# A change to a kernel

A Trainium2 kernel in raw Bass. Each change is traced through the code before it is run; then its result is given, and at the end why.

## The inputs

From the reference program:

~~~python
kernel_name = 'mk_gps_d2_gnn_r16_1be55d'
~~~

The reference program's inputs, by name, type and shape:

~~~text
x: float32 [625, 768]
src: int32 [10000]
dst: int32 [10000]
edge_type_8: int32 [10000]
L0_gnn_W1: float32 [8, 768, 768]
L0_gnn_root1: float32 [768, 768]
L0_gnn_b1: float32 [768]
L0_gnn_W2: float32 [8, 768, 768]
L0_gnn_root2: float32 [768, 768]
L0_gnn_b2: float32 [768]
L0_mix_W_qkv: float32 [768, 2304]
L0_mix_b_qkv: float32 [2304]
L0_mix_W_proj: float32 [768, 768]
L0_mix_b_proj: float32 [768]
L0_mix_random_features: float32 [256, 64]
L0_ffn_Wg: float32 [768, 8]
L0_ffn_bg: float32 [8]
L0_ffn_W1: float32 [8, 768, 192]
L0_ffn_b1: float32 [8, 192]
L0_ffn_W2: float32 [8, 192, 384]
L0_ffn_b2: float32 [8, 384]
L0_ffn_W3: float32 [8, 384, 768]
L0_ffn_b3: float32 [8, 768]
L1_gnn_W1: float32 [768, 1024]
L1_gnn_a_src1: float32 [4, 256]
L1_gnn_a_dst1: float32 [4, 256]
L1_gnn_b1: float32 [1024]
L1_gnn_g1: float32 [1024]
L1_gnn_be1: float32 [1024]
L1_gnn_Wr1: float32 [768, 1024]
L1_gnn_br1: float32 [1024]
L1_gnn_W2: float32 [1024, 768]
L1_gnn_a_src2: float32 [1, 768]
L1_gnn_a_dst2: float32 [1, 768]
L1_gnn_b2: float32 [768]
L1_gnn_g2: float32 [768]
L1_gnn_be2: float32 [768]
L1_gnn_Wr2: float32 [1024, 768]
L1_gnn_br2: float32 [768]
L1_mix_w_qkv: float32 [768, 2304]
L1_mix_w_proj: float32 [768, 768]
L1_mix_ln_in_g: float32 [768]
L1_mix_ln_in_b: float32 [768]
L1_mix_ln_out_g: float32 [768]
L1_mix_ln_out_b: float32 [768]
L1_ffn_router_w: float32 [768, 8]
L1_ffn_router_b: float32 [8]
L1_ffn_w1: float32 [8, 768, 1152]
L1_ffn_b1: float32 [8, 1152]
L1_ffn_w2: float32 [8, 1152, 768]
L1_ffn_b2: float32 [8, 768]
~~~

## The kernel

This version passes the check below. Parts that the changes do not touch are left out, as marked.

~~~python
from contextlib import ExitStack
import concourse.bass as bass
from concourse import mybir
F32 = mybir.dt.float32
F32R = mybir.dt.float32r
I32 = mybir.dt.int32
I16 = mybir.dt.int16
U16 = mybir.dt.uint16
U32 = mybir.dt.uint32
BF16 = mybir.dt.bfloat16
ALU = mybir.AluOpType
ACT = mybir.ActivationFunctionType
AX = mybir.AxisListType
ds = bass.ds
P = 128
NODES = 625
TILES = 5
FULL = TILES - 1
LAST = NODES - FULL * P
COLS = TILES * P
HALF = COLS // 2
EDGES = 10000
EDGE_ROWS = 125
EDGE_COLS = EDGES // EDGE_ROWS
RELS = 8
DIM = 768
KD = DIM // P
# ... lines 28 to 31 left out
GROUPS = RELS * TILES
# ... lines 33 to 39 left out
EXPERTS = 8
# ... lines 41 to 48 left out
SLOT_ROWS = 2 * P
CHOSEN = 2
MORE = NODES * CHOSEN // (SLOT_ROWS + 1)
XSLOTS = EXPERTS + MORE
CHOICES = TILES * CHOSEN
RING = 4
GHEADS, GCOL = 4, 256
# ... lines 56 to 61 left out
    def __init__(self, first, i=0, per=0):
# ... lines 63 to 68 left out
        self.eng, self.sem, self.before, self.n = eng, sem, 0, 0
    def step(self, ins):
        ins.then_inc(self.sem, 1)
        self.n += 1
# ... lines 73 to 75 left out
        self.start, self.per = self.before + self.n, per
        self.before, self.n = self.start + per * i, 0
    def leave(self, times):
        assert self.n == self.per, (self.n, self.per)
        self.before, self.n = self.start + self.per * times, 0
def build(nc, a, out):
    with ExitStack() as ctx:
        def dram(name, shape, dt):
            return nc.dram_tensor(name, shape, dt, kind="Internal").ap()
        def sem(name):
            return ctx.enter_context(nc.semaphore(name))
        def sems(name, n):
            return [sem(f"{name}{k}") for k in range(n)]
        def allocator(stack):
            def one(name, shape, dt):
                return stack.enter_context(nc.sbuf_tensor(name, shape, dt))
            def pair(name, shape):
                return one(name + "_hi", shape, F32R), one(name + "_lo", shape, F32R)
            return one, pair
# ... lines 95 to 100 left out
        XT = keep2("xt", [P, KD, COLS])
        raw = [keep(f"weight_raw{s}", [P, UNIT], F32) for s in range(2)]
        W = [keep2(f"weight{s}", [P, UNIT]) for s in range(2)]
        ident = keep("ident", [P, P], F32)
# ... lines 105 to 113 left out
        ps = ctx.enter_context(nc.psum_tensor("banks", [P, 8, BANK], F32))
# ... lines 115 to 129 left out
        with ExitStack() as here:
            srt, _ = allocator(here)
# ... lines 132 to 168 left out
        with ExitStack() as here:
            aj, _ = allocator(here)
# ... lines 171 to 187 left out
        with ExitStack() as here:
            ma, _ = allocator(here)
# ... lines 190 to 198 left out
        with ExitStack() as here:
            cs, _ = allocator(here)
# ... lines 201 to 212 left out
        with ExitStack() as here:
            g1, g12 = allocator(here)
# ... lines 215 to 218 left out
        with ExitStack() as here:
            g2, g22 = allocator(here)
            XT_more = g22("xt_more", [P, GAT1 // P - KD, COLS])
# ... lines 222 to 224 left out
            diag = [bias_row[0][:, 0:COLS], g2("diag", [P, COLS], F32)]
        late.close()
        with ExitStack() as here:
# ... lines 228 to 236 stand in the diff
            others = fe("others", [P, TILES, EXPERTS], F32)
            top = [fe(f"top{k}", [P, TILES, 8], F32) for k in range(CHOSEN)]
            top_at = [fe(f"top_at{k}", [P, TILES, 8], U32) for k in range(CHOSEN)]
            chosen = fe("chosen", [P, TILES, CHOSEN], F32)
            is_chosen = fe("is_chosen", [P, TILES, CHOSEN, EXPERTS], F32)
# ... lines 242 to 246 left out
            gate_of = fe("gate_of", [P, TILES, CHOSEN, EXPERTS], F32)
            gate = fe("gate", [P, TILES, CHOSEN], F32)
            before_e = fe("before_e", [P, P], F32)
            restart_e = fe("restart_e", [P, EXPERTS, CHOICES], F32)
            ones_e = fe("ones_e", [P, EXPERTS], F32)
            in_tile = fe("in_tile", [P, EXPERTS, CHOICES], F32)
            through = fe("through", [P, EXPERTS, CHOICES], F32)
            rank_of = fe("rank_of", [P, CHOICES, EXPERTS], F32)
            rank_e = fe("rank_e", [P, CHOICES], F32)
# ... lines 256 to 260 left out
            more_of = fe("more_of", [P, CHOICES, EXPERTS], F32)
            spill = fe("spill", [P, CHOICES], F32)
            is_more = fe("is_more", [P, CHOICES], F32)
            first_at = fe("first_at", [P, CHOICES], F32)
            place_f = fe("place_f", [P, CHOICES], F32)
            place = fe("place", [P, CHOICES], I32)
            past_e = fe("past_e", [1, MORE, EXPERTS], F32)
# ... lines 268 to 279 stand in the diff
                out_b = allocator(first)[0]("out_b", [EXPERTS, DIM], F32)
            hT = fe2("hT", [P, HC1, SLOT_ROWS])
        raw_ready = sems("raw_ready", 2)
# ... lines 283 to 313 left out
        a_in = [sems(f"a_in{layer}_", 2) for layer in range(2)]
        a_ready = sems("a_ready", 2)
        cnt_full, cnt_used = sems("cnt_full", 2), sems("cnt_used", 2)
        agg_full, agg_val, agg_hi, agg_done = sems("agg_full", 2), sems("agg_val", 2), sems("agg_hi", 2), sems("agg_done", 2)
        tra_full, tra_used = sems("tra_full", 2), sems("tra_used", 2)
        ends = {e: sem(f"{e}_end") for e in ("pe", "act", "vec")}
# ... lines 320 to 325 stand in the diff
        comb_full = sem("comb_full")
        combT_ready = sem("combT_ready")
        in_b_full = sem("in_b_full")
# ... lines 329 to 334 left out
        slot_ready = [sems(f"slot_ready{n}_", 2) for n in range(2)]
        t_full = sems("t_full", 2)
        t_hi = sems("t_hi", 2)
        t_lo = sems("t_lo", 2)
        eraw_ready = [sems(f"eraw_ready{n}_", RING) for n in range(2)]
        e_hi = sems("e_hi", 2)
        e_lo = sems("e_lo", 2)
        e_used = sems("e_used", 2)
        h_full = sems("h_full", 2)
        h_act = sems("h_act", 2)
        h_lo = sems("h_lo", 2)
# ... lines 346 to 352 stand in the diff
        c_full, c_done = sem("c_full"), sem("c_done")
        gat_in = sems("gat_in", 2)
        late_in = sems("late_in", 2)
# ... lines 356 to 378 left out
        FFN_UNITS = [[(P, KD, HID0), (HP0, HC0, HID0B), (P, HB0, WCOL), (P, HB0, WCOL)],
                     [(P, KD, WCOL)] * 3 + [(P, HC1, YCOL1)] * 3]
        HIDDEN = [[(0, c * HP0, HP0, None, c, 0) for c in range(HC0)] + [(1, c * P, P, 0, HC0 + c, 1) for c in range(HB0)],
                  [(c // 3, c % 3 * P, P, None, c, 0) for c in range(HC1)]]
        OUTPUT = [(2, 2, WCOL, HB0, HC0), (3, 3, YCOL1, HC1, 0)]
        ROWS_AFTER = [0, 2]
# ... lines 385 to 391 stand in the diff
        out_rows = [x[:, :, :].rearrange("p k c -> p (k c)").bitcast(F32).rearrange("p (t d) -> p t d", t=TILES) for x in XT]
        LN_FFN, LN_IN1, LN_MIX_IN, LN_MIX_OUT, LN_GAT = [1, 7], 2, 3, 4, [5, 6]
        ROWS_0, ROWS_H, ROWS_FFN, ROWS_MIX_IN, ROWS_MIX_OUT, ROWS_H1 = 0, TILES, [2 * TILES, 6 * TILES], 3 * TILES, 4 * TILES, 5 * TILES
# ... lines 395 to 400 left out
        GAT = [(GHEADS, 1, KD), (1, DIM // GCOL, GAT1 // P)]
        FREE_A, FREE_B, FREE_C = 4, 2, 2
        FREE_AGG, FREE_TRA, FREE_CNT = 4, 2 * TILES, 2
        AGGS = 2 * KD
# ... lines 405 to 409 left out
        def mm3(pe, dst, s, m, start, stop, after=None):
            ins = pe.matmul(dst, s[0], m[0], start=start, stop=False)
            if after is not None:
                ins.then_inc(after, 1)
            pe.matmul(dst, s[0], m[1], start=False, stop=False)
            return pe.matmul(dst, s[1], m[0], start=False, stop=stop)
        def at(pair, *idx):
            return pair[0][idx], pair[1][idx]
        def unit_view(slot, k, n, rows=P):
# ... lines 419 to 421 left out
        def f32(ap):
            return ap.bitcast(F32)
# ... lines 424 to 429 left out
            for e in ends:
                eng.wait_ge(ends[e], n)
        def groups_of(kd):
# ... lines 433 to 438 stand in the diff
            with eng.Fori(0, XSLOTS // 2 - 1) as i:
                for b in range(2):
                    body(i, b, False)
            for b in range(2):
                body(XSLOTS // 2 - 1, b, b == 1)
        def cols_half(n):
            return slice((n % 2) * HALF, (n % 2 + 1) * HALF)
        def halves(ap):
            return ap.rearrange("p (h n) -> p h n", h=2)
        def wcols(c):
            return slice(c * WCOL, (c + 1) * WCOL)
        block = ctx.enter_context(nc.Block())
        @block.sync
        def _(sp):
# ... lines 453 to 461 left out
            def store():
                sp.dma_start(out[0:FULL * P, :].rearrange("(t p) d -> p t d", p=P), X[:, 0:FULL, :]).then_inc(stored, 16)
                sp.dma_start(out[FULL * P:NODES, :], X[0:LAST, FULL, :]).then_inc(stored, 16)
                sp.wait_ge(stored, 32)
            x = a["x"]
            sp.dma_start(X[:, 0:FULL, :], x[0:FULL * P, :].rearrange("(t p) d -> p t d", p=P)).then_inc(x_in, 16)
            sp.wait_ge(pad_zero, 1)
            sp.dma_start(X[0:LAST, FULL, :], x[FULL * P:NODES, :]).then_inc(x_in, 16)
# ... lines 470 to 544 left out
        def _(pool):
            def split(u, n, rows=P):
# ... lines 547 to 551 left out
                pool.tensor_tensor(hi, raw[s][0:rows, 0:n], zero_col[0:rows, :].broadcast_to([rows, n]), ALU.add).then_inc(hi_ready, 1)
# ... lines 553 to 558 left out
            pool.memset(X[:, FULL, :], 0.0).then_inc(pad_zero, 1)
            pool.memset(ident[:, :], 0.0).then_inc(consts, 1)
# ... lines 561 to 570 left out
            pool.iota(dst_iota[:, :], [[1, COLS]], base=0, channel_multiplier=0, allow_small_or_imprecise_dtypes=True).then_inc(consts, 1)
# ... lines 572 to 581 left out
            for j in range(PAIRS):
                for c in range(2):
                    split(Unit(U_MIX + 2 * j + c), KD * P * (2 - c))
                    while begun < min(EDGE_COLS, (2 * j + c + 1) * 8):
                        pool.indirect_dma_start(out=sorted_dram, out_offset=bass.IndirectOffsetOnAxis(ap=pos_i[:, begun:begun + 1], axis=0),
                                                in_=code_i[:, begun:begun + 1], in_offset=None).then_inc(scattered, 16)
# ... lines 588 to 593 left out
            def expert_splits(n):
# ... lines 595 to 597 left out
                pool.memset(restart_e[:, :, 1:CHOICES], 1.0).then_inc(consts, 1)
                pool.memset(restart_e[:, :, 0:1], 0.0).then_inc(consts, 1)
                pool.memset(before_e[:, :], 0.0).then_inc(consts, 1)
# ... lines 601 to 603 left out
                pool.sem_inc(e_lo[n], RING)
                units = FFN_UNITS[n]
                def low(i, b):
                    for c, (rows, k, cols) in enumerate(units):
                        s = (b * len(units) + c) % RING
                        hi, lo = at(W4[s], slice(0, rows), slice(0, k * cols))
# ... lines 610 to 613 left out
                for t in range(TILES):
                    rows = LAST if t == FULL else P
                    for k in range(CHOSEN):
                        j = t * CHOSEN + k
                        pool.indirect_dma_start(out=slot_rows_dram, out_offset=bass.IndirectOffsetOnAxis(ap=place[0:rows, j:j + 1], axis=0),
                                                in_=XE[0:rows, t, :], in_offset=None).then_inc(sent, 16)
                with pool.Fori(0, XSLOTS // 2) as i:
                    for b in range(2):
# ... lines 622 to 633 stand in the diff
            split_rest(U_MIX1, 4, 2, UNIT)
            split_rest(U_XL[0], GHEADS, 2, KD * GCOL)
            split_rest(U_XL[1], DIM // GCOL, 2, GAT1 // P * GCOL)
# ... lines 637 to 639 left out
        def _(act):
            def std_of(n):
                act.wait_ge(ln_var, TILES * (n + 1))
                act.activation(std[:, :], mv[:, :, 1], ACT.Sqrt, bias=eps_col[:, :]).then_inc(ln_std, 1)
            def transposes_hi(start, kd=KD):
                g = start
                for t in range(TILES):
                    for ks in groups_of(kd):
                        (into, k), n = chunk_of(ks[0]), len(ks)
# ... lines 649 to 658 left out
            act.dma_start(bias_row[0][:, :], a["L0_mix_b_qkv"][2 * DIM:3 * DIM].partition_broadcast(P)).then_inc(bias_in, 16)
            act.dma_start(bias_row[1][:, :], a["L0_mix_b_proj"].partition_broadcast(P)).then_inc(bias_in, 16)
# ... lines 661 to 664 left out
            act.dma_start(slot_rows_dram.rearrange("(s p) d -> p s d", p=P), zero_row[:, :].unsqueeze(1).broadcast_to([P, 2 * XSLOTS, DIM])).then_inc(cleared, 16)
# ... lines 666 to 670 left out
            with act.Fori(0, PAIRS) as j:
                for n in range(2):
                    act.wait_ge(A_full, 12 * j + 2 * n + 2)
                    act.activation(halves((qT, kT)[n][0][:, :]), ps[:, 2 * n:2 * n + 2, 0:HALF], ACT.Identity,
                                   bias=qk_bias[:, ds(n * KD + j, 1)]).then_inc(A_hi, 2)
# ... lines 676 to 679 left out
                for s in range(2):
# ... lines 681 to 686 left out
                    for n in range(2):
                        act.wait_ge(A_full, 12 * j + 4 * s + 2 * n + 6)
                        act.activation(halves(phi_qT[0][:, n, :]), ps[:, 2 * n:2 * n + 2, 0:HALF], ACT.Relu).then_inc(A_hi, 2)
# ... lines 690 to 696 left out
            act.dma_start(bias_row[0][:, :], a["L0_gnn_b1"].partition_broadcast(P)).then_inc(bias_in, 16)
            act.dma_start(bias_row[1][:, :], a["L0_gnn_b2"].partition_broadcast(P)).then_inc(bias_in, 16)
# ... lines 699 to 703 left out
            for layer in range(2):
# ... lines 705 to 708 left out
                act.sem_inc(a_ready[layer], FREE_BUF)
                with act.Fori(0, RELS // 2) as i:
                    for b in range(2):
# ... lines 712 to 714 left out
                        for n in range(AGGS):
                            act.wait_ge(agg_val[layer], FREE_AGG + AGGS * (2 * i + b) + n + 1)
                            act.activation(XT[0][:, n // 2, cols_half(n)], agg_f[n % 3][:, :], ACT.Copy).then_inc(agg_hi[layer], 1)
# ... lines 718 to 724 stand in the diff
                    act.dma_start(in_b_rows[m][0:EXPERTS * count, 0:width], src.rearrange("e (c p) -> (e c) p", p=width)).then_inc(gate_in, 16)
                std_of(LN_FFN[n])
                transposes_hi(TR_FFN[n])
                for m, (count, width) in enumerate(IN_B[n]):
                    act.wait_ge(in_b_full, 2 * n + m + 1)
                    act.activation(in_b[m][0:width, 0:EXPERTS * count], ps[0:width, 3 + m, 0:EXPERTS * count], ACT.Copy).then_inc(in_b_ready, 1)
# ... lines 731 to 737 stand in the diff
                def high(i, b, c):
                    u = (2 * i + b) * len(units) + c
                    s = (b * len(units) + c) % RING
# ... lines 741 to 747 left out
                def rows_hi(i, b):
                    for q in range(Q_T):
                        act.wait_ge(t_full[n], FREE_IN + 3 * (2 * i + b) + q + 1)
                        act.activation(XT[0][:, 2 * q:2 * q + 2, b * SLOT_ROWS:(b + 1) * SLOT_ROWS],
                                       ps[:, T_BANK + q, :].rearrange("p (k n) -> p k n", k=2), ACT.Copy).then_inc(t_hi[n], 1)
                def slot(i, b, last):
# ... lines 754 to 756 left out
                        rows_in(i + 1, b)
                    for v in range(len(units)):
                        for g, (unit, _, width, _, into, m) in enumerate(steps):
                            if unit != v:
                                continue
# ... lines 762 to 771 stand in the diff
                            high(i, b, v + AHEAD)
                    act.wait_ge(y_used[n], FREE_Y + 2 * OUTPUT[n][1] * (2 * i + b + 1))
                    act.dma_start(slot_at(slot_out_dram[n], i, b), y_rows[b][:, :, :]).then_inc(y_out[n][b], 16)
                for c in range(AHEAD):
                    high(0, 0, c)
                act.wait_ge(sent, 16 * CHOICES * (n + 1))
# ... lines 778 to 784 left out
            for t, name in ((in_gain, "ln_in_g"), (in_shift, "ln_in_b"), (out_gain, "ln_out_g"), (out_shift, "ln_out_b")):
                act.dma_start(t[:, :], a["L1_mix_" + name].partition_broadcast(P)).then_inc(mix_in, 16)
# ... lines 787 to 802 left out
            def gat(layer):
# ... lines 804 to 814 left out
                def weights_hi(g):
# ... lines 816 to 821 left out
                    act.activation(hi[:, FULL, :], ps[:, 5, 0:P], ACT.Copy).then_inc(pt_hi, 1)
                def exponentials(g):
                    act.wait_ge(e_ready, seen + g + 1)
                    act.activation(g_e[g % 2][:, :], g_e[g % 2][:, :], ACT.Exp, bias=g_neg[:, g % 2:g % 2 + 1]).then_inc(e_exp, 1)
# ... lines 826 to 837 left out
                for k, n in enumerate(("be", "br")):
                    act.dma_start(a_row[k][:, :], a[f"L1_gnn_{n}{layer + 1}"].partition_broadcast(P)).then_inc(late_in[layer], 16)
# ... lines 840 to 842 left out
            for k, n in enumerate(("L1_gnn_a_src1", "L1_gnn_a_dst1")):
                act.dma_start(a_row1[k][:, :], a[n].rearrange("h c -> (h c)").partition_broadcast(P)).then_inc(gat_in[0], 16)
            for n in row1:
                act.dma_start(row1[n][:, :], a[f"L1_gnn_{n}1"].partition_broadcast(P)).then_inc(gat_in[0], 16)
            gat(0)
            end_phase(act, "act", 11)
            for k, n in enumerate(("L1_gnn_a_src2", "L1_gnn_a_dst2")):
                act.dma_start(a_row2[k][:, :], a[n].rearrange("h c -> (h c)").partition_broadcast(P)).then_inc(gat_in[1], 16)
            act.dma_start(bias_row[0][:, :], a["L1_gnn_b2"].partition_broadcast(P)).then_inc(gat_in[1], 16)
            act.dma_start(bias_row[1][:, :], a["L1_gnn_g2"].partition_broadcast(P)).then_inc(gat_in[1], 16)
# ... lines 853 to 857 left out
        def _(vec):
# ... lines 859 to 888 left out
            def add_products(start, rows, bias=None, units=2, cols=WCOL):
                for j in range(units * TILES):
                    g = start + j
                    c, t = j // TILES, j % TILES
                    col = slice(c * cols, (c + 1) * cols)
                    vec.wait_ge(prod_full, g + 1)
                    vec.tensor_tensor(rows[:, t, col], ps[:, g % 8, 0:cols],
                                      rows[:, t, col] if bias is None else bias[:, col], ALU.add).then_inc(prod_used, 1)
# ... lines 897 to 929 left out
            every = [EDGE_ROWS, GROUPS, EDGE_COLS]
# ... lines 931 to 973 left out
            vec.sem_inc(A_done, FREE_A)
            vec.sem_inc(B_done, FREE_B)
            vec.sem_inc(C_done, FREE_C)
            with vec.Fori(0, PAIRS) as j:
# ... lines 978 to 982 left out
                for n in range(2):
# ... lines 984 to 986 left out
                    vec.tensor_tensor(v_f[:, t, :], ps[:, 4 + n, 0:w * P].rearrange("p (t d) -> p t d", t=w),
                                      bias_row[0][:, ds(j * P, P)].unsqueeze(1).broadcast_to([P, w, P]), ALU.add).then_inc(B_val, 1)
# ... lines 989 to 1009 left out
                vec.scalar_tensor_tensor(lo, ps[:, 6:8, 0:HALF], MIX0_SCALE, f32(hi), ALU.mult, ALU.subtract).then_inc(C_done, 2)
# ... lines 1011 to 1021 left out
            vec.sem_inc(slot_done, FREE_SUM)
            with vec.Fori(0, SLOTS // 2) as i:
# ... lines 1024 to 1030 left out
                for b in range(2):
# ... lines 1032 to 1035 left out
                    vec.tensor_tensor(block_of, block_of, ps[:, 2 * b:2 * b + 2, 0:HALF], ALU.add).then_inc(slot_done, 1)
# ... lines 1037 to 1043 left out
            for layer in range(2):
# ... lines 1045 to 1052 left out
                vec.sem_inc(cnt_used[layer], FREE_CNT)
                vec.sem_inc(agg_val[layer], FREE_AGG)
                vec.sem_inc(agg_done[layer], FREE_DONE)
                vec.sem_inc(tra_used[layer], FREE_TRA)
                with vec.Fori(0, RELS // 2) as i:
                    for b in range(2):
                        for n in range(2):
                            vec.wait_ge(cnt_full[layer], 4 * i + 2 * b + n + 1)
                            vec.tensor_scalar(cnt_m[:, n, :], ps[:, 6 + n, 0:HALF], 1.0, None, ALU.max).then_inc(cnt_used[layer], 1)
# ... lines 1062 to 1066 left out
                        for n in range(AGGS + 1):
                            if n < AGGS:
                                vec.wait_ge(agg_full[layer], FREE_BUF * AGGS + AGGS * (2 * i + b) + n + 1)
                                vec.wait_ge(agg_done[layer], AGGS * (2 * i + b) + n + 1)
                                vec.tensor_tensor(agg_f[n % 3][:, :], ps[:, n % 4, 0:HALF], inv[b][:, n % 2, :], ALU.mult).then_inc(agg_val[layer], 1)
                            if n > 0:
                                m = n - 1
                                vec.wait_ge(agg_hi[layer], AGGS * (2 * i + b) + m + 1)
                                vec.tensor_tensor(XT[1][:, m // 2, cols_half(m)], agg_f[m % 3][:, :], f32(XT[0][:, m // 2, cols_half(m)]),
# ... lines 1076 to 1083 left out
            def experts(n):
                normalise(LN_FFN[n], X, XE)
                transposes_lo(TR_FFN[n])
                vec.wait_ge(gate_in, 16 * (5 + 4 * n))
                order.step(vec.tensor_copy(gate_w[0][:, :, :], gate_raw[:, :, :]))
# ... lines 1089 to 1097 stand in the diff
                    order.wait()
                    vec.tensor_tensor(diff[:, :, :], scores[:, :, :], total[:, :].unsqueeze(2).broadcast_to(every), ALU.subtract).then_inc(gate_arg, 1)
                    vec.wait_ge(gate_exp, n + 1)
# ... lines 1101 to 1104 left out
                    order.step(vec.tensor_tensor(choice[:, :, :], expo[:, :, :], share[:, :].unsqueeze(2).broadcast_to(every), ALU.mult))
                    order.wait()
                values = (scores, choice)[n]
                vec.wait_ge(consts, 14 + 6 * (n + 1))
                for k in range(CHOSEN):
# ... lines 1110 to 1118 left out
                    ins = vec.tensor_tensor(is_chosen[:, :, k, :], chosen[:, :, k].unsqueeze(2).broadcast_to(every),
                                            iota_e[:, :].unsqueeze(1).broadcast_to(every), ALU.is_equal)
# ... lines 1121 to 1126 left out
                        ins.then_inc(chosen_ready, 1)
                if n == 0:
                    vec.tensor_tensor(diff[:, :, :], scores[:, :, :], top[0][:, :, 0].unsqueeze(2).broadcast_to(every), ALU.subtract).then_inc(gate_arg, 1)
# ... lines 1130 to 1136 stand in the diff
                order.wait()
                order.step(vec.tensor_scalar(need_e[:, :], through[:, :, CHOICES - 1], float(SLOT_ROWS - 1), None, ALU.add))
                order.step(vec.tensor_tensor(in_tile[:, :, :], through[:, :, :], in_tile[:, :, :], ALU.subtract))
                order.wait()
                order.step(vec.tensor_scalar(need_es[:, :], need_e[:, :], SLOT_ROWS.bit_length() - 1, None, ALU.arith_shift_right))
                order.step(vec.tensor_tensor(rank_of[:, :, :], ps[:, 1, 0:CHOICES * EXPERTS].rearrange("p (j e) -> p j e", e=EXPERTS),
                                             in_tile[:, :, :].rearrange("p e j -> p j e"), ALU.add))
# ... lines 1144 to 1167 left out
                vec.tensor_copy(place[:, :], place_f[:, :]).then_inc(placed, 1)
# ... lines 1169 to 1200 left out
                vec.tensor_copy(combT[:, 0:FULL * P], ps[0:EXPERTS, 5, 0:FULL * P]).then_inc(combT_ready, 1)
                vec.tensor_copy(combT[:, FULL * P:COLS], ps[0:EXPERTS, 6, 0:P]).then_inc(combT_ready, 1)
                add_products(PR_FFN[n], X)
                steps = HIDDEN[n]
                _, units, cols, _, _ = OUTPUT[n]
                def rows_lo(i, b):
                    for q in range(Q_T):
                        vec.wait_ge(t_hi[n], 3 * (2 * i + b) + q + 1)
                        hi, lo = at(XT, slice(None), slice(2 * q, 2 * q + 2), slice(b * SLOT_ROWS, (b + 1) * SLOT_ROWS))
# ... lines 1210 to 1217 stand in the diff
                    vec.wait_ge(y_out[n][b], 16 * i + 16)
                    for y in range(2 * units):
# ... lines 1220 to 1232 stand in the diff
                        order.step(vec.scalar_tensor_tensor(X[rows, t, :], out_rows[k][rows, t, :], gate[rows, t, k:k + 1], X[rows, t, :], ALU.mult, ALU.add))
                order.wait()
            experts(0)
# ... lines 1236 to 1265 left out
            vec.sem_inc(c_added, FREE_BUF)
# ... lines 1267 to 1272 left out
            for t in range(TILES):
                own = csum[:, t, t * P:(t + 1) * P]
                vec.tensor_tensor(own, own, ident[:, :], ALU.add).then_inc(c_added, 1)
# ... lines 1276 to 1282 left out
            def gat(layer):
# ... lines 1284 to 1288 left out
                width = units * GCOL
                def xl_chunk(h, u, t):
# ... lines 1291 to 1297 left out
                    for k in range(2):
                        sums = part_of[k][:, t, u:u + 1] if units > 1 else alpha[k][h % 2][:, t:t + 1]
                        col = slice((h * units + u) * GCOL, (h * units + u + 1) * GCOL)
# ... lines 1301 to 1305 left out
                def diagonal(h):
# ... lines 1307 to 1314 left out
                    for t in range(TILES):
                        vec.tensor_scalar(diag[layer][:, t * P:(t + 1) * P], ident[:, :], alpha[0][h % 2][:, t:t + 1], None, ALU.mult).then_inc(diag_ready, 1)
# ... lines 1317 to 1337 left out
                def weights_lo(g):
# ... lines 1339 to 1341 left out
                    vec.tensor_tensor(lo[:, FULL, :], ps[:, 5, 0:P], f32(hi[:, FULL, :]), ALU.subtract).then_inc(pt_done, 1)
# ... lines 1343 to 1374 left out
                bias, gain = (row1["b"], row1["g"]) if layer == 0 else bias_row
# ... lines 1376 to 1413 left out
        def _(pe):
# ... lines 1415 to 1427 left out
            def products(start, first, act_of, kd=KD, units=2, cols=WCOL):
                g = start
                for c in range(units):
                    pe.wait_ge(unit_ready, first + c + 1)
# ... lines 1432 to 1508 left out
            pe.sem_inc(slot_full, FREE_HOT)
# ... lines 1510 to 1519 left out
            for layer in range(2):
# ... lines 1521 to 1525 left out
                pe.sem_inc(agg_full[layer], FREE_BUF * AGGS)
                with pe.Fori(0, RELS // 2) as i:
                    for b in range(2):
# ... lines 1529 to 1543 left out
                        for c in range(2):
                            pe.wait_ge(unit_ready, U_REL[layer] + 4 * i + 2 * b + c + 1)
                            w = unit_view(c, KD, WCOL)
                            for t in range(TILES):
                                n = c * TILES + t
                                pe.wait_ge(tra_used[layer], FREE_TRA - 2 + 2 * TILES * (2 * i + b) + n + 1)
                                for k in range(KD):
                                    ins = mm3(pe, ps[:, 4 + n % 2, 0:WCOL], at(XT, slice(None), k, slice(t * P, (t + 1) * P)), at(w, slice(None), k),
                                              k == 0, k == KD - 1)
# ... lines 1553 to 1555 left out
            def experts(n):
                transposes(TR_FFN[n], XE, ROWS_FFN[n])
                pe.wait_ge(tr_done, TR_FFN[n] + SET)
                pe.wait_ge(gate_in, 16 * (5 + 4 * n))
                for m, (count, width) in enumerate(IN_B[n]):
# ... lines 1561 to 1576 stand in the diff
                    ins.then_inc(rank_full, 1)
                pe.wait_ge(comb_ready, n + 1)
                for t in range(TILES):
                    ins = pe.transpose(ps[0:EXPERTS, 5 + t // 4, (t % 4) * P:(t % 4 + 1) * P], comb[:, t, :], ident[:, :])
# ... lines 1581 to 1583 left out
                for j in range(2 * TILES):
                    pe.wait_ge(prod_used, PR_FFN[n] + j - 7)
                    c, t = j // TILES, j % TILES
                    pe.matmul(ps[:, (PR_FFN[n] + j) % 8, 0:WCOL], combT[:, t * P:(t + 1) * P], out_b[:, wcols(c)], start=True, stop=True).then_inc(prod_full, 1)
                pe.wait_ge(prod_used, PR_FFN[n] + SET)
                steps, sizes = HIDDEN[n], FFN_UNITS[n]
                first_y, units, cols, ks, first_h = OUTPUT[n]
                def rows_t(i, b):
                    pe.wait_ge(slot_ready[n][b], 16 * i + 16)
                    for q in range(Q_T):
                        pe.wait_ge(t_lo[n], 3 * (2 * i + b) + q + 1)
                        for k in range(2):
                            for half in range(2):
                                ins = pe.transpose(ps[:, T_BANK + q, (2 * k + half) * P:(2 * k + half + 1) * P],
                                                   slot_in[b][:, half, (2 * q + k) * P:(2 * q + k + 1) * P], ident[:, :])
                        ins.then_inc(t_full[n], 1)
                def slot(i, b, last):
                    def weights(u):
                        pe.wait_ge(e_lo[n], RING + (2 * i + b) * len(sizes) + u + 1)
                        rows, k, width = sizes[u]
                        return unit_view((b * len(sizes) + u) % RING, k, width, rows)
                    pe.wait_ge(t_lo[n], FREE_T + 3 * (2 * i + b + 1))
                    before_u = -1
                    for g, (u, col, width, src, _, _) in enumerate(steps):
                        done = 2 * len(steps) * i + b * len(steps)
                        after = None
                        if u != before_u:
                            after = e_used[n] if u > 0 else None
# ... lines 1612 to 1628 stand in the diff
                            w = weights(first_y + c)
                        pe.wait_ge(y_used[n], 2 * units * (2 * i + b) + y + 1)
                        for k in range(ks):
                            ins = mm3(pe, ps[:, 2 + half, 0:cols], at(hT, slice(None), first_h + k, slice(half * P, (half + 1) * P)),
                                      at(w, slice(None), k), k == 0, k == ks - 1, e_used[n] if k == 0 and half == 0 else None)
                        ins.then_inc(y_full[n], 1)
                    pe.drain().then_inc(e_used[n], 1)
                pe.sem_inc(e_used[n], RING)
                pe.sem_inc(t_full[n], FREE_IN)
# ... lines 1638 to 1758 left out
~~~

## The check

Each version is built for the chip and then run in the instruction-level simulator with its race detector on. The run must end, and the outputs must be finite and agree with the reference within bounds. A version can fail by a data race, a semaphore race, a deadlock, NaN or inf, wrong values, a read of memory that it has not written, or a refusal by the build. The simulator fills memory that was never written with NaN and refuses most reads of bytes that still belong to an earlier tile. The race detector takes semaphore waits and drains, with what follows from them, as order. Queue order serves between TensorE's matmuls and transposes, except in the row-tile case below; on another engine it does not order a compute instruction's write after an earlier compute instruction's read, whatever the distance. It also counts as data races, when nothing orders them, two engines on one PSUM bank and 32-partition quadrant, reads included; two matmuls from different row tiles of one tiling mode into one bank and quadrant; and two Pool instructions in which different Q7 cores both read or both write the same 16 partitions, the cores being counted from each operand's start partition. A wait on an engine's compute instruction covers its earlier compute instructions. Most reads of SBUF or PSUM bytes last written under another tensor's name are refused, padding included.

## Change 1, to the kernel above

~~~diff
--- before.py
+++ after.py
@@ -228,9 +228,8 @@
             fe, fe2 = allocator(here)
             raw_more = [fe(f"weight_raw{s}", [P, UNIT], F32) for s in range(2, RING)]
             W_more = [fe2(f"weight{s}", [P, UNIT]) for s in range(2, RING)]
-            gate_raw = fe("gate_raw", [P, KD, EXPERTS], F32)
             gate_w = fe2("gate_w", [P, KD, EXPERTS])
-            gate_b = fe("gate_b", [P, EXPERTS], F32)
+            gate_b = fe("gate_b", [EXPERTS, 1], F32)
             iota_e = fe("iota_e", [P, EXPERTS], F32)
             scores = fe("scores", [P, TILES, EXPERTS], F32)
             choice = fe("choice", [P, TILES, EXPERTS], F32)
@@ -268,12 +267,15 @@
             slot_expert_f = fe("slot_expert_f", [1, XSLOTS], F32)
             slot_expert = fe("slot_expert", [1, XSLOTS], I32)
             iota_m = fe("iota_m", [1, MORE], F32)
-            in_b_rows = [fe(f"in_b_rows{m}", [P, P], F32) for m in range(2)]
             in_b = [fe(f"in_b{m}", [P, EXPERTS * HC1], F32) for m in range(2)]
             slot_in = [fe(f"slot_in{s}", [P, 2, DIM], F32) for s in range(2)]
-            h_f = [fe(f"h_f{s}", [P, SLOT_ROWS], F32) for s in range(2)]
+            h_f = [fe(f"h_f{s}", [P, SLOT_ROWS], F32) for s in range(5)]
             with ExitStack() as first:
-                combT = allocator(first)[0]("combT", [EXPERTS, COLS], F32)
+                start = allocator(first)[0]
+                scoresT = start("scoresT", [EXPERTS, COLS], F32)
+                combT = scoresT
+                gate_raw = start("gate_raw", [P, KD, EXPERTS], F32)
+                in_b_rows = [start(f"in_b_rows{m}", [P, P], F32) for m in range(2)]
             y_rows = [bias_rows, fe("y_rows", [P, 2, DIM], F32)]
             with ExitStack() as first:
                 XE = allocator(first)[0]("xe_rows", [P, TILES, DIM], F32)
@@ -320,6 +322,7 @@
         gate_in = sem("gate_in")
         gate_split = sem("gate_split")
         gate_full = sem("gate_full")
+        scoresT_ready = sem("scoresT_ready")
         gate_arg = sem("gate_arg")
         gate_exp = sem("gate_exp")
         comb_ready = sem("comb_ready")
@@ -346,7 +349,7 @@
         y_full = sems("y_full", 2)
         y_used = sems("y_used", 2)
         y_out = [sems(f"y_out{n}_", 2) for n in range(2)]
-        back = sem("back")
+        back = sems("back", 2)
         mix_in, kv_rows, kv_full, norm_done = sem("mix_in"), sem("kv_rows"), sem("kv_full"), sem("norm_done")
         c_in = sems("c_in", 2)
         c_added = sem("c_added")
@@ -385,7 +388,9 @@
         IN_B = [[(HC0, HP0), (HB0, P)], [(HC1, P)]]
         Q_T = KD // 2
         T_BANK = 5
-        FREE_H, FREE_LO, FREE_Y, FREE_T, FREE_IN = 2, 2, 2, Q_T, 2 * Q_T
+        H_BANKS = (0, 1, 4)
+        FREE_H = FREE_LO = [5, 3]
+        FREE_Y, FREE_T, FREE_IN = 2, Q_T, 2 * Q_T
         AHEAD = RING - 1
         SPLITS = [XSLOTS * len(u) for u in FFN_UNITS]
         RAW4, W4 = raw + raw_more, W + W_more
@@ -433,6 +438,11 @@
             return [range(c, min(c + 3, kd)) for c in range(0, kd, 3)]
         def chunk_of(g):
             return (XT, g) if g < KD else (XT_more, g - KD)
+        def hidden_at(n, b, g, width):
+            s = (b * len(HIDDEN[n]) + g) % FREE_H[n]
+            per = 2 if n == 0 else 1
+            at_col = s % per * SLOT_ROWS
+            return ps[0:width, H_BANKS[s // per], at_col:at_col + SLOT_ROWS], h_f[s][0:width, :]
         def slot_at(base, i, b):
             return base[ds((2 * i + b) * SLOT_ROWS, SLOT_ROWS), :].rearrange("(h p) d -> p h d", p=P)
         def slot_pairs(eng, body):
@@ -622,12 +632,12 @@
                         low(i, b)
                 for b in range(2):
                     pool.wait_ge(y_out[n][b], 16 + 16 * (XSLOTS // 2))
-                for t in range(TILES):
-                    rows = LAST if t == FULL else P
-                    for k in range(CHOSEN):
+                for k in range(CHOSEN):
+                    for t in range(TILES):
+                        rows = LAST if t == FULL else P
                         j = t * CHOSEN + k
                         pool.indirect_dma_start(out=out_rows[k][0:rows, t, :], out_offset=None, in_=slot_out_dram[n],
-                                                in_offset=bass.IndirectOffsetOnAxis(ap=place[0:rows, j:j + 1], axis=0)).then_inc(back, 16)
+                                                in_offset=bass.IndirectOffsetOnAxis(ap=place[0:rows, j:j + 1], axis=0)).then_inc(back[k], 16)
             after_phase(pool, 7)
             expert_splits(0)
             pool.wait_ge(e_used[0], RING + SPLITS[0])
@@ -718,7 +728,7 @@
                 end_phase(act, "act", (5, 7)[layer])
             def experts(n, router_w, router_b, out_bias, in_biases):
                 act.dma_start(gate_raw[:, :, :], chunks(router_w)).then_inc(gate_in, 16)
-                act.dma_start(gate_b[:, :], router_b.partition_broadcast(P)).then_inc(gate_in, 16)
+                act.dma_start(gate_b[:, :], router_b.rearrange("(e o) -> e o", o=1)).then_inc(gate_in, 16)
                 act.dma_start(out_b[:, :], out_bias).then_inc(gate_in, 16)
                 for m, src in enumerate(in_biases):
                     count, width = IN_B[n][m]
@@ -731,7 +741,7 @@
                 act.wait_ge(gate_arg, n + 1)
                 act.activation(expo[:, :, :], diff[:, :, :], ACT.Exp).then_inc(gate_exp, 1)
                 act.wait_ge(in_b_ready, 2 + n)
-                act.sem_inc(h_act[n], FREE_H)
+                act.sem_inc(h_act[n], FREE_H[n])
                 act.sem_inc(y_out[n][0], 16)
                 act.sem_inc(y_out[n][1], 16)
                 steps, units = HIDDEN[n], FFN_UNITS[n]
@@ -762,10 +772,10 @@
                             at_step = 2 * len(steps) * i + b * len(steps) + g
                             act.wait_ge(h_lo[n], at_step + 1)
                             act.wait_ge(h_full[n], at_step + 1)
-                            bank = (b * len(steps) + g) % 2
+                            full, exact = hidden_at(n, b, g, width)
                             bias = in_b[m][0:width, ds(e * IN_B[n][m][0] + (g if m == 0 else g - IN_B[n][0][0]), 1)]
-                            act.activation(hT[0][0:width, into, :], ps[0:width, bank, 0:SLOT_ROWS], ACT.Gelu, bias=bias)
-                            act.activation(h_f[bank][0:width, :], ps[0:width, bank, 0:SLOT_ROWS], ACT.Gelu, bias=bias).then_inc(h_act[n], 1)
+                            act.activation(hT[0][0:width, into, :], full, ACT.Gelu, bias=bias)
+                            act.activation(exact, full, ACT.Gelu, bias=bias).then_inc(h_act[n], 1)
                         if v == ROWS_AFTER[n] and not last:
                             rows_hi(i + b, 1 - b)
                         if not (last and v + AHEAD >= len(units)):
@@ -1089,9 +1099,10 @@
                 order.wait()
                 vec.tensor_tensor(gate_w[1][:, :, :], gate_raw[:, :, :], f32(gate_w[0][:, :, :]), ALU.subtract).then_inc(gate_split, 1)
                 every = [P, TILES, EXPERTS]
-                vec.wait_ge(gate_full, n + 1)
-                order.step(vec.tensor_tensor(scores[:, :, :], ps[:, 0, 0:TILES * EXPERTS].rearrange("p (t e) -> p t e", t=TILES),
-                                             gate_b[:, :].unsqueeze(1).broadcast_to(every), ALU.add))
+                vec.wait_ge(gate_full, 2 * n + 1)
+                vec.tensor_scalar(halves(scoresT[:, :]), ps[0:EXPERTS, 0:2, 0:HALF], gate_b[:, :], None, ALU.add).then_inc(scoresT_ready, 1)
+                vec.wait_ge(gate_full, 2 * (n + 1))
+                order.step(vec.tensor_copy(scores[:, :, :], ps[:, 2, 0:TILES * EXPERTS].rearrange("p (t e) -> p t e", t=TILES)))
                 order.wait()
                 if n == 1:
                     order.step(vec.tensor_reduce(total[:, :], scores[:, :, :], AX.X, ALU.max))
@@ -1130,7 +1141,7 @@
                 by_expert = [P, CHOICES, EXPERTS]
                 flat = is_chosen[:, :, :, :].rearrange("p t k e -> p (t k) e")
                 vec.wait_ge(rank_full, 2 * (n + 1))
-                order.step(vec.tensor_copy(in_tile[:, :, :].rearrange("p e j -> p j e"), ps[:, 2, 0:CHOICES * EXPERTS].rearrange("p (j e) -> p j e", e=EXPERTS)))
+                order.step(vec.tensor_copy(in_tile[:, :, :].rearrange("p e j -> p j e"), ps[:, 7, 0:CHOICES * EXPERTS].rearrange("p (j e) -> p j e", e=EXPERTS)))
                 order.wait()
                 order.step(vec.tensor_tensor_scan(through[:, :, :].rearrange("p e j -> p (e j)"), restart_e[:, :, :].rearrange("p e j -> p (e j)"),
                                                   in_tile[:, :, :].rearrange("p e j -> p (e j)"), 0.0, ALU.mult, ALU.add))
@@ -1210,8 +1221,8 @@
                         vec.tensor_tensor(lo, ps[:, T_BANK + q, :].rearrange("p (k n) -> p k n", k=2), f32(hi), ALU.subtract).then_inc(t_lo[n], 1)
                 def slot(i, b, last):
                     for g, (unit, _, width, _, into, _) in enumerate(steps):
-                        vec.wait_ge(h_act[n], FREE_H + 2 * len(steps) * i + b * len(steps) + g + 1)
-                        vec.tensor_tensor(hT[1][0:width, into, :], h_f[(b * len(steps) + g) % 2][0:width, :], f32(hT[0][0:width, into, :]),
+                        vec.wait_ge(h_act[n], FREE_H[n] + 2 * len(steps) * i + b * len(steps) + g + 1)
+                        vec.tensor_tensor(hT[1][0:width, into, :], hidden_at(n, b, g, width)[1], f32(hT[0][0:width, into, :]),
                                           ALU.subtract).then_inc(h_lo[n], 1)
                         if unit == ROWS_AFTER[n] and unit != (steps + [(None,)])[g + 1][0] and not last:
                             rows_lo(i + b, 1 - b)
@@ -1220,13 +1231,13 @@
                         c, half = y // 2, y % 2
                         vec.wait_ge(y_full[n], 2 * units * (2 * i + b) + y + 1)
                         vec.tensor_copy(y_rows[b][:, half, c * cols:(c + 1) * cols], ps[:, 2 + y % 2, 0:cols]).then_inc(y_used[n], 1)
-                vec.sem_inc(h_lo[n], FREE_LO)
+                vec.sem_inc(h_lo[n], FREE_LO[n])
                 vec.sem_inc(t_lo[n], FREE_T)
                 vec.sem_inc(y_used[n], FREE_Y)
                 rows_lo(0, 0)
                 slot_pairs(vec, slot)
-                vec.wait_ge(back, 16 * CHOICES * (n + 1))
                 for k in range(CHOSEN):
+                    vec.wait_ge(back[k], 16 * TILES * (n + 1))
                     order.wait()
                     for t in range(TILES):
                         rows = slice(0, LAST if t == FULL else P)
@@ -1561,16 +1572,19 @@
                     pe.transpose(ps[0:width, 3 + m, 0:EXPERTS * count], in_b_rows[m][0:EXPERTS * count, 0:width],
                                  ident[0:EXPERTS * count, 0:EXPERTS * count]).then_inc(in_b_full, 1)
                 pe.wait_ge(gate_split, n + 1)
+                for c in range(2):
+                    for k in range(KD):
+                        ins = mm3(pe, ps[0:EXPERTS, c, 0:HALF], at(gate_w, slice(None), k), at(XT, slice(None), k, cols_half(c)), k == 0, k == KD - 1)
+                ins.then_inc(gate_full, 1)
+                pe.wait_ge(scoresT_ready, n + 1)
                 for t in range(TILES):
-                    for k in range(KD):
-                        ins = mm3(pe, ps[:, 0, t * EXPERTS:(t + 1) * EXPERTS], at(XT, slice(None), k, slice(t * P, (t + 1) * P)),
-                                  at(gate_w, slice(None), k), k == 0, k == KD - 1)
+                    ins = pe.transpose(ps[:, 2, t * EXPERTS:(t + 1) * EXPERTS], scoresT[:, t * P:(t + 1) * P], ident[0:EXPERTS, 0:EXPERTS])
                 ins.then_inc(gate_full, 1)
                 pe.wait_ge(chosen_ready, n + 1)
                 pe.wait_ge(masks, 3 + n)
                 flat = is_chosen[:, :, :, :].rearrange("p t k e -> p (t k e)")
                 per = CHOSEN * EXPERTS
-                for bank, mask in ((1, before_e), (2, None)):
+                for bank, mask in ((1, before_e), (7, None)):
                     for rows, col in ((P, slice(0, FULL * per)), (LAST, slice(FULL * per, TILES * per))):
                         m = f32(ones_r[0:rows, :]) if mask is None else mask[0:rows, :]
                         ins = pe.matmul(ps[:, bank, col], m, flat[0:rows, col], start=True, stop=True)
@@ -1612,17 +1626,17 @@
                             w, before_u = weights(u), u
                         rows, k_of, _ = sizes[u]
                         if src is not None and u != steps[g - 1][0]:
-                            pe.wait_ge(h_lo[n], FREE_LO + done + g)
+                            pe.wait_ge(h_lo[n], FREE_LO[n] + done + g)
                         pe.wait_ge(h_act[n], done + g + 1)
-                        bank = (b * len(steps) + g) % 2
+                        full, _ = hidden_at(n, b, g, width)
                         for k in range(k_of):
                             m = at(XT, slice(None), k, slice(b * SLOT_ROWS, (b + 1) * SLOT_ROWS)) if src is None else at(hT, slice(0, rows), src + k)
-                            ins = mm3(pe, ps[0:width, bank, 0:SLOT_ROWS], at(w, slice(None), k, slice(col, col + width)), m, k == 0, k == k_of - 1,
+                            ins = mm3(pe, full, at(w, slice(None), k, slice(col, col + width)), m, k == 0, k == k_of - 1,
                                       after if k == 0 else None)
                         ins.then_inc(h_full[n], 1)
                         if u == ROWS_AFTER[n] and u != (steps + [(None,)])[g + 1][0] and not last:
                             rows_t(i + b, 1 - b)
-                    pe.wait_ge(h_lo[n], FREE_LO + 2 * len(steps) * i + (b + 1) * len(steps))
+                    pe.wait_ge(h_lo[n], FREE_LO[n] + 2 * len(steps) * i + (b + 1) * len(steps))
                     for y in range(2 * units):
                         c, half = y // 2, y % 2
                         if half == 0:
~~~

### Trace

1. The hunks in order:
 - SBUF: `gate_raw` and `in_b_rows` move into the `first` stack with the new `scoresT`, of which `combT` becomes an alias. `gate_b` shrinks to `[EXPERTS, 1]`, and `h_f` grows from 2 to 5 slots.
 - Semaphores: `scoresT_ready` is new, and `back` becomes two semaphores.
 - Constants: `H_BANKS = (0, 1, 4)` and `FREE_H = FREE_LO = [5, 3]`.
 - `hidden_at` maps a step to a PSUM region and an `h_f` slot.
 - Pool: the gathers run k-outer and signal `back[k]`.
 - ACT: the `gate_b` DMA and the initial `h_act` credit change, and both Gelu instructions use `hidden_at`.
 - Vector: scores go through `scoresT`; the count matrix is read from bank 7; `h_lo`, `h_f` and `back[k]` are altered.
 - PE: the router is computed transposed into banks 0 and 1, then transposed into bank 2. The rank total goes to bank 7, and the hidden matmuls use `hidden_at`.

2. Moved SBUF tensors. The `first` stack holds 640*4 = 2560, plus KD*8*4 = 192, plus two of 512: 3776 bytes per partition. `y_rows` behind it takes 2*768*4 = 6144, so these tensors appear to lie in its range. Is any of them read after `y_rows[1]` is written? Their reads (gate split, bias transposes, score transposes, combine products) all come before the slot loop, and vector writes `y_rows` only after `y_full`. In the second layer each that is used again is written under its own name before use. Net growth elsewhere is about 3072 - 192 - 1024 bytes, less the smaller `gate_b`; the whole total cannot be formed.

3. `gate_b`. The DMA fills `[8, 1]`, and `vec.wait_ge(gate_in, 16 * (5 + 4 * n))` precedes its use. The scalar operand spans 8 partitions, like `ps[0:EXPERTS, 0:2, 0:HALF]`. The number of DMAs on `gate_in` is unchanged. This closes.

4. Transposed router. For c = 0, 1 PE writes `[8, 320]` into bank c, with `gate_w` stationary `[128, 8]` and XT moving `[128, 320]`; 320 is under 512. One increment follows both halves, and matmuls complete in order, so `gate_full >= 2n+1` covers both banks. Vector writes `scoresT` and increments. PE waits `scoresT_ready >= n+1`, transposes five `[8, 128]` pieces into 40 columns of bank 2, and raises `gate_full` to 2n+2. Vector waits for exactly that. All 640 columns of `scoresT` are written. Both layers' counts match: 1, 2, then 3, 4.

5. `combT` shares `scoresT`. Does the combine write overtake the transposes' reads? Vector has waited for the second `gate_full`, raised by the last transpose, and writes `combT` much later. The reads are ordered before it.

6. Rank total in bank 7. PE writes after `chosen_ready`, and vector reads after `rank_full >= 2 * (n + 1)`. Combine products later reuse all banks; their `prod_used` wait alone does not cover the rank read, but `comb_ready`, waited for before the comb transposes, comes from later vector work. The lines from rank to comb are partly left out. Nothing shown opens a conflict.

7. `back`. Each `back[k]` receives 5 gathers of 16 per layer, or 80; vector waits for `16 * TILES * (n + 1)`, which is 80 and then 160. Each total needs every gather of its own k, so no other increments can meet it. This closes.

8. Slot map in layer 0. `per = 2`, and s runs over 0..4. Slots 0 and 1 give bank 0, columns 0..255 and 256..511. Slots 2 and 3 give bank 1 in the same manner. Slot 4 gives bank 4. In layer 1 `per = 1`, so each of three slots has its own bank. The values of HC0 and HB0 are left out, so whether the modulo closes across pairs is not settled from the printed lines.

9. Hidden credits. PE waits `pe.wait_ge(h_act[n], done + g + 1)`, and ACT began with `act.sem_inc(h_act[n], FREE_H[n])`, 5 in layer 0. First trip: g = 0 needs 1 and g = 1 needs 2, both met by the credit with no Gelu done. Region reuse is protected: g = 5 in the running count needs 6, so step 0's Gelu is done. Is bank sharing between neighbours protected too?

10. Step 0 ends with `ins.then_inc(h_full[n], 1)`. ACT passes `act.wait_ge(h_full[n], at_step + 1)` with 1, and reads bank 0, columns 0..255, twice. PE meanwhile goes on to step 1. If that is still a unit-0 chunk, `src` is None and there is no `h_lo` wait; `weights` is not called again. Its matmuls write bank 0, columns 256..511, on partitions 0..width-1, so they share quadrant 0 with ACT's read. Nothing makes PE wait for that Gelu.

11. Does this depend on HC0 being at least 2? If HC0 were 1, step 1 would enter unit 1 and wait `h_lo >= 5 + done + 1`, which protects bank 0. Then steps 2 and 3 (slots 2 and 3, bank 1) lie in unit 1; `u != steps[g - 1][0]` is false at both, so no `h_lo` wait is present. Their `h_act` thresholds 3 and 4 are under the credit 5. If HC0 is 2, the entry wait falls at g = 2, and g = 3 is open just the same. A conflict between a write at an odd slot and the previous slot's Gelu remains.

12. Could disjoint columns excuse it? The Trainium skill's PSUM page states that TensorE writing while ScalarE reads the same bank and quadrant raises a collision even at disjoint columns, and the reader may get wrong data. The check counts the same pair as a race. The old form alternated whole banks 0 and 1 with credit 2, so step g waited for the Gelu of g-2 in its own bank.

13. Other bank traffic. Bank 4 was last read by ACT's input-bias copy or by vector's products. PE waits `prod_used` for all of them, and `h_act` credit follows `in_b_ready`. Banks 2 and 3 hold y and 5 to 7 the row transposes, apart from the hidden banks.

14. hT reuse with larger `h_lo` credit. In layer 0 ACT's step a needs vector's steps through a-5; with five steps per slot that is the same `into` chunk. In layer 1 a lag of 3 is shorter than the slot. PE's output reads precede the next slot's matmul, whose `h_full` ACT awaits.

15. Weighing. The waits balance, so no hang is forecast, and the router data is written before it is read. The unordered pair in bank 0 or 1 of layer 0 occurs in the first slot, with PE holding unspent credit. The forecast is a PSUM bank conflict between the matmul of an odd slot and the Gelu of the slot beside it.

Verdict before the run: it fails with a data race (chance of passing: 4 in 100).

### Result

The version failed with a data race.

~~~text
PsumBankConflict: PSUM bank conflict (core 0): Activation READ(banks) and the earlier PE WRITE(banks) both use PSUM bank 0, partitions 0-31, and nothing orders them: the earlier instruction is PE instruction #7816 and engine Activation is only synchronized with PE instructions through #7798.
Prior Instruction I-9831 :  PE Matmult out=[dt.float32@banks_set+256:[[4096, 96], [1, 256]]] in=[dt.float32r@xt_hi_set+3200:[[3840, 128], [1, 256]], dt.float32r@weight0_lo_set+1056:[[2304, 128], [1, 96]]] start_tensor_calc=False stop_tensor_calc=True tile_size=(128, 128) tile_position=(0, 0)  update:S[h_full0]++1
Current Instruction I-2093 : ACT Activation out=[dt.float32r@hT_hi_set:[[2304, 96], [1, 256]]] in=[dt.float32@banks_set:[[4096, 96], [1, 256]], dt.float32@in_b0_set:R[Activation_tmp_2091][[72, 96], [1, 1]], 1, 0] func=ActivationFunctionType.Gelu 
~~~

## Trying a fix

Step 10 found it: PE #7816 ends the 18 matmuls of step 1 at `banks_set+256`, while the step 0 Gelu is synchronized only through #7798. `hidden_at` must give neighbours separate banks, and PE must wait at distance 3; the h_f credit can stay 5.

~~~diff
--- before.py
+++ after.py
@@ -441,7 +441,5 @@
         def hidden_at(n, b, g, width):
             s = (b * len(HIDDEN[n]) + g) % FREE_H[n]
-            per = 2 if n == 0 else 1
-            at_col = s % per * SLOT_ROWS
-            return ps[0:width, H_BANKS[s // per], at_col:at_col + SLOT_ROWS], h_f[s][0:width, :]
+            return ps[0:width, H_BANKS[s % len(H_BANKS)], 0:SLOT_ROWS], h_f[s][0:width, :]
         def slot_at(base, i, b):
             return base[ds((2 * i + b) * SLOT_ROWS, SLOT_ROWS), :].rearrange("(h p) d -> p h d", p=P)
@@ -1628,5 +1626,5 @@
                         if src is not None and u != steps[g - 1][0]:
                             pe.wait_ge(h_lo[n], FREE_LO[n] + done + g)
-                        pe.wait_ge(h_act[n], done + g + 1)
+                        pe.wait_ge(h_act[n], FREE_H[n] - len(H_BANKS) + done + g + 1)
                         full, _ = hidden_at(n, b, g, width)
                         for k in range(k_of):
~~~

Layer 0 now uses banks 0, 1, 4, 0, 1. Step 3 needs a count of 6, so the step 0 Gelu is done; step 4 needs 7. The next slot restarts at bank 0, but the `h_lo` wait before the outputs already covers every Gelu. Layer 1 keeps its thresholds. The map relies on five layer 0 steps, likely from the credit of 5. The remaining risk is a hidden fault in the moved tensors or left-out lines. Chance of passing: 87 in 100.

The patched version passed the check.

The pass confirms that the patch cures the fault; the patched version was not run on a chip. PE may still lead ACT by up to three layer 0 steps within a slot, one per bank. The credit of 5 alone would have let the change lead by five, but with two chunks in unit 0 the `h_lo` waits at g = 2 and before the outputs already held that lead to three. The packing of two results in a bank is given up, and five `h_f` slots stay. Five layer 0 steps remained a guess at a left-out line. Neither hunk was tested alone. The try said that PE must wait at distance 3, but with two chunks in unit 0 and five steps the `h_lo` wait at g = 2 already covers the Gelus of steps 0 and 1, which are all that the new `h_act` thresholds of steps 3 and 4 ask for in banks 0 and 1. By the printed waits the new bank map removes the fault, and the second hunk adds no order that this case needs.

## Why change 1 failed

The rule is in the check, and the Trainium skill's PSUM page measures the same: two engines collide on one bank and quadrant even at disjoint columns. Before the change, steps alternated between banks 0 and 1 with a credit of 2, so a matmul waited for the last Gelu in its bank. A chip would be harmed when the two accesses overlap in time: the page measures error 1004 and wrong data for the reader (not run here).

The trace in hindsight. The forecast was right. Steps 9, 10 and 12 decided it and hold. Step 8 left HC0 and HB0 open, and step 14's five steps per slot rest on them. The message's 96 partitions and weight offset 1056 = 5 * 192 + 96 point to two chunks in unit 0, so step 10's case is the real one and step 11's HC0 = 1 branch is not needed. The patched version keeps the transposed router, the `combT` alias and the split `back`, so the matters weighed in steps 2 to 7 did not fail the check. The trace named no second fault, and the run showed none.

To carry over. When two PSUM buffers share a bank and a 32-partition quadrant, check that the matmul into one is ordered with the other engine's read of the other; disjoint columns do not separate them.
